# A change to a kernel

A Trainium2 kernel in Tile. Each change is traced through the code before it is run; then its result is given, and at the end why.

## The inputs

From the reference program:

~~~python
kernel_name = 'mk_gnn_preln_d1_gnn_r8_49c34e'
_drawn_inputs = setup_inputs
def setup_inputs(seed: int=0):
    np.random.seed(seed)
    _w = jnp.asarray
    def _rec_inputs():
        import jax
        import jax.numpy as jnp
        _gk = jax.random.key(seed)
        x = -0.000202 + 1 * jax.random.normal(jax.random.fold_in(_gk, 1), (12500, 128), jnp.float32)
        _s = jax.random.randint(jax.random.fold_in(_gk, 2), (200000,), 0, 12500, jnp.int32)
        _d = jax.random.randint(jax.random.fold_in(_gk, 3), (200000,), 0, 12500, jnp.int32)
        _loop = jnp.arange(12500, dtype=jnp.int32)
        src = jnp.concatenate([_s, _d, _loop])
        dst = jnp.concatenate([_d, _s, _loop])
        _o = jnp.argsort(dst, stable=True)
        src = src[_o]
        dst = dst[_o]
        edge_attr_64 = 0.000155561 + 1.00019 * jax.random.normal(jax.random.fold_in(_gk, 11), (412500, 64), jnp.float32)
        return (x, src, dst, edge_attr_64)
    x, src, dst, edge_attr_64 = _rec_inputs()
    def _L0_gnn_setup():
        import jax, jax.numpy as jnp
        import numpy as np
        N_NODES, N_EDGES = (6250, 75000)
        NODE_DIM, EDGE_DIM = (128, 64)
        H, HD = (4, 32)
        key = jax.random.key(seed)
        k = jax.random.split(key, 6)
        node_features = jax.random.normal(k[0], (N_NODES, NODE_DIM), jnp.float32)
        edge_indices = jax.random.randint(k[1], (2, N_EDGES), 0, N_NODES, jnp.int32)
        edge_features = jax.random.normal(k[2], (N_EDGES, EDGE_DIM), jnp.float32)
        W_node = jax.random.normal(k[3], (H * HD, NODE_DIM), jnp.float32) / np.sqrt(NODE_DIM).astype(np.float32)
        W_edge = jax.random.normal(k[4], (H * HD, EDGE_DIM), jnp.float32) / np.sqrt(EDGE_DIM).astype(np.float32)
        a = jax.random.normal(k[5], (H, 3 * HD), jnp.float32)
        return {'node_features': node_features, 'edge_indices': edge_indices, 'edge_features': edge_features, 'W_node': W_node, 'W_edge': W_edge, 'a': a}
    _L0_gnn_all = _L0_gnn_setup()
    _L0_gnn_in = {k: v for k, v in _L0_gnn_all.items() if k in ('W_node', 'W_edge', 'a')}
    del _L0_gnn_all
    return {'x': x, 'src': src, 'dst': dst, 'edge_attr_64': edge_attr_64, 'L0_gnn_W_node': _L0_gnn_in['W_node'], 'L0_gnn_W_edge': _L0_gnn_in['W_edge'], 'L0_gnn_a': _L0_gnn_in['a']}
def setup_inputs(seed=0):
    import zlib
    import numpy as np
    out = dict(_drawn_inputs(seed))
    spreads = {}
    factors = {}
    for name, (base, spread) in spreads.items():
        noise = np.random.default_rng([zlib.crc32(name.encode()), seed]).standard_normal(out[name].shape)
        drawn = base * np.exp(spread * noise) if base else spread * noise
        out[name] = jnp.asarray(drawn.astype(out[name].dtype))
    for name, factor in factors.items():
        out[name] = (out[name] * factor).astype(out[name].dtype)
    return out
~~~

## The kernel

This version passes the check below. Parts that the changes do not touch are left out, as marked.

~~~python
from contextlib import ExitStack
import concourse.bass as bass
import concourse.tile as tile
from concourse import mybir
from concourse.bass import ds
from concourse.masks import make_identity
from concourse._compat import with_exitstack
F32 = mybir.dt.float32
BF16 = mybir.dt.bfloat16
I32 = mybir.dt.int32
U8 = mybir.dt.uint8
AF = mybir.ActivationFunctionType
OP = mybir.AluOpType
AX = mybir.AxisListType
ENG = mybir.EngineType
P = 128
N = 12500
D = 128
E = 412500
K = 64
H = 4
HD = D // H
T = 7
CE = T * P
CT = 2 * T
NCH = -(-E // CE)
LAST = -(-(E - (NCH - 1) * CE) // P)
SB = 4
CB = 2 * SB - 1
NBT = -(-NCH // CB)
ALONE = 4
NSC = -(-(NCH + CB) // 2)
NC2 = NSC * 2
HALF = 4 * P
MB = 2
MC = MB * CB
W = 32
RING = 4
AHEAD = 4
EARLY = 4
NB = -(-N // P)
NQ = NB * (P // W)
GB = 7
XB = 9
LOOSE = 1
XS = 3
RAW = (T * CB, XB)
R = 2 * SB * H
NQT = P // R
AW = HD + 3
HB = HD + 1
HS = AW + 1
ROW = H * HS
RUN = 256
BUF = max(CE, MC * 2 * AW)
BANKS = 2
BIG = 2.0**100
ROWSEMS = 8
NODE = H * 4
LEVELS = 5
RINGS = 8192
EPS = 1e-5
WQ = 50
COUNTED = 24
FIRST = 2
NEXT = 3
HALFROW = 2 * HS
SPAN = NEXT * ROW + HALFROW
def tiles_of(c):
    return 0 if c >= NCH else T if c < NCH - 1 else LAST
def chunk_of(b):
    return min(b * CB, NCH)
def merges():
    pairs = [(b, b + MB - 1) for b in range(0, NBT - ALONE, MB)]
    return pairs + [(b, b) for b in range(len(pairs) * MB, NBT)]
def merge_of(b):
    return next((i, j) for i, j in merges() if i <= b <= j)
def chunks_of(first, last):
    return chunk_of(last + 1) - chunk_of(first)
def base_of(b):
    return sum(4 * n for _, n, behind in parts() if behind < b)
def parts():
    got, b0 = [], 0
    for n in [GB] * (NB // GB - 1) + [GB - GB // 2, GB // 2]:
        last = (b0 + n) * P + 2 * W
        b = next((b for _, b in merges() if chunk_of(b + 1) * CE * N >= last * E), NBT - 1)
        got.append((b0, n, b if b0 + n < NB else NBT - 1))
        b0 += n
    return got
def groups_of(n):
    if n <= 4:
        return [(0, n, 0)]
    return [(0, 4, 0), (n - 4, 4, n - 4)]
# ... lines 94 to 106 left out
):
    nc = tc.nc
    NG = -(-NC2 // P)
    const = ctx.enter_context(tc.tile_pool(name="const", bufs=1))
    dram = ctx.enter_context(tc.tile_pool(name="dram", bufs=1, space=bass.MemoryType.DRAM))
    padded = dram.tile([NB * P + 1, ROW], F32, name="table")
    table = padded[:NB * P, :]
    near = dram.tile([NB * P, H], F32, name="near")
    near_b = near.bitcast(U8).rearrange("n c -> (n c)")
    pens = dram.tile([NC2, CE + 1], F32, name="pens")
    ident = const.tile([P, P], F32, name="ident")
    make_identity(nc, ident)
    rsame = const.tile([P, W], F32, name="rsame")
    tsel = const.tile([P, P // W], F32, name="tsel")
    riota = const.tile([P, W], F32, name="riota")
    nc.gpsimd.iota(riota, pattern=[[1, W]], base=0, channel_multiplier=0,
                   allow_small_or_imprecise_dtypes=True)
    eps = const.tile([P, 1], F32, name="eps")
    nc.gpsimd.memset(eps, EPS)
    rcol = const.tile([P, 1], F32, name="rcol")
    pid_c = const.tile([P, 1], I32, name="pid_c")
    nc.gpsimd.iota(pid_c, pattern=[[0, 1]], base=0, channel_multiplier=1)
    floor = const.tile([P, NC2], F32, name="floor")
    acc = const.tile([P, WQ, AW], F32, name="acc")
    wall = const.tile([P, ROW], F32, name="wall")
    fresh = const.tile([P, 1], I32, name="fresh")
    lastm = const.tile([P, NC2, 2], U8, name="lastm")
    new = const.tile([P, NC2], F32, name="new")
    shared = const.tile([P, NC2], I32, name="shared")
    q0 = shared[0:1, :]
    q_rel = shared[W:W + 1, :]
    least_b = const.tile([1, NBT, CB + 1], I32, name="least_b")
    wa3 = const.tile([P, 2 * SB, R], F32, name="wa3")
    ext = const.tile([P, NG, 3], F32, name="ext")
    bad = const.tile([1, NC2], F32, name="bad")
    left_row = bad[:, :NSC]
    logits = const.tile([P, T, R], F32, name="logits")
    pen_sb = const.tile([R, 2, CE + 1], F32, name="pen_sb")
    total = const.tile([1, 1], I32, name="total")
    marks = const.tile([1, 3, NC2], F32, name="marks")
    lowest, highest, bases = (marks[:, k, :] for k in range(3))
    lw = const.tile([P, CB, W * H], F32, name="lw")
    power = const.tile([P, LEVELS], I32, name="power")
    for k in range(LEVELS):
        nc.vector.memset(power[:, k:k + 1], W >> (k + 1))
    gate = const.tile([P, 1], F32, name="gate")
    carry_m = const.tile([P, 1], F32, name="carry_m")
    carry = const.tile([P, AW - 1], F32, name="carry")
    def open_constants():
        nc.vector.memset(carry, 0.0)
        nc.vector.memset(carry_m, 0.0)
        nc.vector.memset(pen_sb, 0.0)
        nc.vector.memset(logits, 0.0)
    def set_constants():
# ... lines 161 to 166 left out
        for b in range(NBT):
            if b == NBT - 1 or base_of(b + 1) > base_of(b):
                c = chunk_of(b + 1) - 1
                nc.vector.memset(highest[:, c:c + 1], float(base_of(b) + WQ - 2))
        for at in sorted({base_of(b) for b in range(NBT)}):
            of = [b for b in range(NBT) if base_of(b) == at]
            nc.vector.memset(bases[:, chunk_of(of[0]):chunk_of(of[-1] + 1)], float(at))
    near_sems = [tc.alloc_semaphore(f"near{k}") for k in range(2)]
    near_done = [0, 0]
    late_sems, late_done = [tc.alloc_semaphore("late")], [0]
    pen_sems = [tc.alloc_semaphore(f"pen{k}") for k in range(2)]
    pen_done = [0, 0]
    row_sems = [tc.alloc_semaphore(f"rows{k}") for k in range(ROWSEMS)]
    row_done = [0] * ROWSEMS
    indices = ctx.enter_context(tc.tile_pool(name="indices", bufs=AHEAD))
    opening = ctx.enter_context(tc.tile_pool(name="ring0", bufs=1))
    second = ctx.enter_context(tc.tile_pool(name="ring1", bufs=1))
    def index(b):
        t = indices.tile([P, CB, 2, T], I32, name="ends")
        nc.sync.dma_start(t.rearrange("p q w t -> p (q w t)"), ends[:, chunk_of(b) * 2 * T:(chunk_of(b) + CB) * 2 * T])
        return t
    with (
        tc.manual_schedule(),
        tc.tile_pool(name="prep3", bufs=2) as p3,
        tc.tile_pool(name="prep1", bufs=1) as p1,
        tc.tile_pool(name="prep2", bufs=2) as p2,
        tc.tile_pool(name="prep_ps1", bufs=1, space=bass.MemoryType.PSUM) as pp1,
        tc.tile_pool(name="prep_ps", bufs=2, space=bass.MemoryType.PSUM) as pps,
    ):
        early = [index(0)]
        raw = [pool.tile([P, T * CB, ROW], F32, name="hs") for pool in (opening, second)]
        def gather_raw(k):
            for i in range(RAW[k]):
                nc.gpsimd.indirect_dma_start(
                    out=raw[k][:, i, :D], out_offset=None, in_=x[:, :],
                    in_offset=bass.IndirectOffsetOnAxis(ap=early[k][:, i % CB, 0, i // CB:i // CB + 1], axis=0))
        gather_raw(0)
        wn = p1.tile([P, D], F32, name="wn")
        nc.scalar.dma_start(wn, w_node)
        we = p1.tile([P, 2, K], F32, name="we")
        for s in range(2):
            nc.scalar.dma_start(we[:, s, :], w_edge)
        ac = p1.tile([P, 3], F32, name="ac")
        nc.scalar.dma_start(ac, a_col)
        first = p1.tile([P, 1], F32, name="first")
        nc.scalar.activation(first, eps, AF.Sqrt)
        pid = p1.tile([P, 1], I32, name="pid")
        nc.vector.tensor_copy(pid, pid_c)
        pr = p1.tile([P, 2], I32, name="pr")
        nc.vector.tensor_scalar(pr[:, 0:1], pid, W - 1, None, op0=OP.bitwise_and)
        nc.vector.tensor_scalar(pr[:, 1:2], pid, 5, None, op0=OP.arith_shift_right)
        prf = p1.tile([P, 2], F32, name="prf")
# ... lines 219 to 226 left out
        tn = p1.tile([P, NB, H], F32, name="tn")
        loaded = []
        def load_extents():
            for g in range(NG):
                n = min(P, NC2 - g * P)
                dch = p3.tile([P, XB, D], F32, name="xg", bufs=5).rearrange("p b d -> p (b d)")[:, :CE].bitcast(I32)
                nc.sync.dma_start(dch[:n, :], dstc[g * P:g * P + n, :])
                loaded.append(dch)
        def lines():
            t = p3.tile([P, XB, D], F32, name="xg", bufs=5).rearrange("p b d -> p (b d)")
            return t[:, :NC2], t[:, NC2:2 * NC2]
        def extent(g):
            n = min(P, NC2 - g * P)
            dch = loaded[g]
            pen = p3.tile([P, XB, ROW], F32, name="rows", bufs=4).rearrange("p b d -> p (b d)")[:, :CE + 1]
            rise = p3.tile([P, XB, D], F32, name="xg", bufs=5).rearrange("p b d -> p (b d)")[:, :CE - 1].bitcast(I32)
            nc.vector.memset(pen[:, ::CE], -BIG)
            for a, b in ((0, CE // 2), (CE // 2, CE - 1)):
                held = pps.tile([P, CE // 2], F32, name="pt", bufs=3)
# ... lines 246 to 252 left out
        class Rows:
            pass
        sizes = [XS, 2 * XS] + [XB] * 8 + [2 * XS, 2 * XS, XS, NB - 8 * XB - 8 * XS]
        def load_rows(b0, n):
            s = Rows()
            s.b0, s.n, s.rows = b0, n, None
            at = b0 - NB
            if at >= 0:
                s.rows = raw[0][:, at:at + n, :] if at < RAW[0] else raw[1][:, at - RAW[0]:at - RAW[0] + n, :]
                s.x = s.rows[:, :, :D]
                return parted(s)
            full = min(n, (N - b0 * P) // P)
            s.x = p3.tile([P, XB, D], F32, name="xg", bufs=5)
# ... lines 266 to 272 left out
        def parted(s):
            n = s.n
            s.stats = p2.tile([P, XB, 2, 3], F32, name="stats", bufs=5)
            s.units = []
            for i0 in range(0, n, XS):
                u = Rows()
                u.s, u.i0, u.m = s, i0, min(XS, n - i0)
                u.hn = u.hT = None
                s.units.append(u)
            return s
        def measure(u):
            s = u.s
            for i in range(u.i0, u.i0 + u.m):
                nc.vector.bn_stats(s.stats[:, i, :, :].rearrange("p a b -> p (a b)"), s.x[:, i, :])
        def combine(s):
            n = s.n
            tot = p2.tile([P, XB, 2], F32, name="tot", bufs=5)
            nc.vector.tensor_tensor(tot[:, :n, :], s.stats[:, :n, 0, 1:], s.stats[:, :n, 1, 1:], op=OP.add)
            dif = p2.tile([P, XB], F32, name="dif", bufs=5)
            nc.vector.tensor_tensor(dif[:, :n], s.stats[:, :n, 0, 1], s.stats[:, :n, 1, 1], op=OP.subtract)
            nc.vector.scalar_tensor_tensor(dif[:, :n], dif[:, :n], D / 4.0, dif[:, :n], op0=OP.mult, op1=OP.mult)
            nc.vector.tensor_tensor(dif[:, :n], dif[:, :n], tot[:, :n, 1], op=OP.add)
            s.mean2, s.var = tot[:, :n, 0], dif[:, :n]
        def root(s):
            n = s.n
            s.rstd = p2.tile([P, XB], F32, name="rstd", bufs=5)
            nc.scalar.activation(s.rstd[:, :n], s.var, AF.Sqrt, bias=eps, scale=1.0 / D)
        def deviate(s):
            n = s.n
            nc.vector.reciprocal(s.rstd[:, :n], s.rstd[:, :n])
            s.shift = p2.tile([P, XB], F32, name="shift", bufs=5)
            nc.vector.scalar_tensor_tensor(s.shift[:, :n], s.mean2, -0.5, s.rstd[:, :n], op0=OP.mult, op1=OP.mult)
        def of_vector(u):
            return (u.s.b0 + u.i0) // XS % 3 == 0 and u.m == XS
        def normalize(u, own):
            s = u.s
            if u.hn is None:
                u.hn = p2.tile([P, XS, D], F32, name="hn", bufs=4)
            for i in own:
                k = slice(u.i0 + i, u.i0 + i + 1)
                if i or not of_vector(u):
                    nc.scalar.activation(u.hn[:, i, :], s.x[:, k, :].rearrange("p b d -> p (b d)"), AF.Identity,
                                         scale=s.rstd[:, k], bias=s.shift[:, k])
                else:
                    nc.vector.tensor_scalar(u.hn[:, i, :], s.x[:, k, :].rearrange("p b d -> p (b d)"),
                                            s.rstd[:, k], s.shift[:, k], op0=OP.mult, op1=OP.add)
        def turn(u):
            u.pt = pps.tile([P, XS, P], F32, name="pt", bufs=3)
            for i in range(u.m):
                nc.tensor.transpose(u.pt[:, i, :], u.hn[:, i, :], ident)
        def keep_turned(u):
            u.hT = p2.tile([P, XS, P], F32, name="hT", bufs=5)
            nc.vector.tensor_scalar(u.hT[:, :u.m, :], u.pt[:, :u.m, :], 0.0, None, op0=OP.max)
        def project(u):
            u.ph = pps.tile([P, XS, ROW], F32, name="ph")
            for i in range(u.m):
                nc.tensor.matmul(u.ph[:, i, :], u.hT[:, i, :], wall, start=True, stop=True)
        def keep_rows(u):
            s = u.s
            if s.rows is None:
                s.rows = p3.tile([P, XB, ROW], F32, name="rows", bufs=4)
            rows = s.rows[:, u.i0:u.i0 + u.m, :]
            nc.scalar.copy(rows, u.ph[:, :u.m, :])
        def set_ones(u):
            rows = u.s.rows[:, u.i0:u.i0 + u.m, :]
            nc.vector.memset(rows.rearrange("p b (h k) -> p b h k", h=H)[:, :, :, HD:HD + 2], 1.0)
        def write(s):
            nc.scalar.dma_start(table[s.b0 * P:(s.b0 + s.n) * P, :].rearrange("(b p) c -> p b c", p=P),
                                s.rows[:, :s.n, :])
        def keep_logits(s):
            nc.vector.tensor_copy(tn[:, s.b0:s.b0 + s.n, :],
                                  s.rows[:, :s.n, :].rearrange("p b (h k) -> p b h k", h=H)[:, :, :, AW])
        def keep_near():
            pn = pp1.tile([P, H * P], F32, name="pn")[:NB, :].rearrange("p (h i) -> p h i", h=H)
            for h in range(H):
                nc.tensor.transpose(pn[:, h, :], tn[:, :, h], ident)
            turned = p1.tile([NB, P, H], F32, name="turned")
            nc.scalar.copy(turned.rearrange("b p h -> b h p"), pn)
            nc.sync.dma_start(near.rearrange("(b p) h -> b (p h)", p=P), turned.rearrange("b p h -> b (p h)"))
# ... lines 352 to 355 left out
        def load_next():
            s = load_rows(starts[len(groups)], sizes[len(groups)])
            groups.append(s)
            units.extend(s.units)
            if len(groups) == 3:
                early.append(index(1))
                gather_raw(1)
            if len(groups) == tables:
                early.extend(index(b) for b in range(2, AHEAD))
        class Step:
            def __init__(self, engine, busy, lag, behind, rank, emit):
                self.engine, self.busy, self.lag, self.behind, self.rank, self.emit = engine, busy, lag, behind, rank, emit
        def lead_in():
# ... lines 369 to 426 left out
        a_diag = p1.tile([P, 3, H], F32, name="a_diag")
        pw = pp1.tile([P, D], F32, name="pw")
        pa = pp1.tile([P, 2 * H], F32, name="pb")
        wall_h = wall.rearrange("p (h k) -> p h k", h=H)
        def prepare_wall():
            nc.vector.tensor_tensor(a_diag, ac[:, :, None].to_broadcast([P, 3, H]),
                                    tsel[:, None, :].to_broadcast([P, 3, H]), op=OP.mult)
            nc.tensor.transpose(pw, wn, ident)
            nc.tensor.matmul(pa, wn, a_diag[:, 0:2, :].rearrange("p j h -> p (j h)"), start=True, stop=True)
        def set_wall():
            nc.vector.tensor_copy(wall_h[:, :, :HD], pw.rearrange("p (h d) -> p h d", h=H))
            nc.vector.tensor_copy(wall_h[:, :, AW - 1], pa[:, :H])
            nc.vector.tensor_copy(wall_h[:, :, AW], pa[:, H:])
        def edge_matrix():
            pe = pp1.tile([P, H], F32, name="pw")
            nc.tensor.matmul(pe, we.rearrange("p s k -> p (s k)"), a_diag[:, 2, :], start=True, stop=True)
            for s in range(2):
                for j in range(CB):
                    c = 2 * j + s
                    at = (j + (j >= SB)) * R + (c if c < CB else c + 1) % (CB + 1) * H
                    if j == CB // 2:
                        at = CB // 2 * R + (c % CB * H + R if s else (CB - 1) * H)
                    nc.vector.tensor_copy(wa3.rearrange("p j r -> p (j r)")[s * K:(s + 1) * K, at:at + H],
                                          pe[s * K:(s + 1) * K, :])
        def chunk_ranges():
# ... lines 452 to 455 left out
            pb = [pp1.tile([P, H * P], F32, name="pn")[:, :NC2], pp1.tile([P, NC2], F32, name="pb")]
# ... lines 457 to 503 left out
    work = stack.enter_context(tc.tile_pool(name="work", bufs=1))
    rings = [opening, second] + [stack.enter_context(tc.tile_pool(name=f"ring{k}", bufs=1)) for k in range(2, RING)]
    ps = stack.enter_context(tc.tile_pool(name="ps", bufs=1, space=bass.MemoryType.PSUM))
    bank = ps.tile([P, 2 * T * R + W + GB * 4], F32, name="exr")
# ... lines 508 to 511 left out
    more_ps = ps.tile([P, 512], F32, name="more")
    bits_ps = more_ps[:, :LEVELS * T * CB].bitcast(I32).rearrange("p (k i) -> p k i", k=LEVELS)
    here_ps = more_ps[:, LEVELS * T * CB:LEVELS * T * CB + MC * 2].rearrange("p (c j) -> p c j", j=2)
    z_ps = ps.tile([4 * R, CE], F32, name="z")
    sums_ps = ps.tile([P, 4 * RUN], F32, name="pa")
    wide_ps = sums_ps.rearrange("p (g c) -> p g c", g=2)[:, :, :SPAN]
    summed = [0]
    def open_sums():
        summed[0] += 1
        at = summed[0] % 4 * RUN
        return sums_ps[:, at:at + RUN]
    nc.scalar.copy(rows_ps, riota)
    away = work.tile([P, CB * T], I32, name="away")
    pick = work.tile([P, T, CB, W * H // 2], F32, name="pick")
    class Batch:
        pass
    def load(s):
        odd = s.b % 2
        s.eft = work.tile([P, SB, CE], F32, name="eft")
        k0 = (s.c0 + odd) * K
        n = SB - odd
        nc.sync.dma_start(s.eft[:, :n, :], ef[k0:k0 + n * P, :].rearrange("(j p) e -> p j e", p=P))
    def load_near(s):
        _, at = nc.values_load_multi_w_load_instructions(
            least_b[0:1, s.b, :s.chunks], engines=[ENG.SP], min_val=0, max_val=(NB * P - W) * NODE,
            skip_runtime_bounds_check_because="a dst is at most N, and N + W at most NB * P")
        for i, v in enumerate(at):
            by_itself(nc.sync.dma_start(
                lw[:, i, :].bitcast(U8),
                near_b[ds(v, W * NODE)].rearrange("(o c) -> o c", o=1).to_broadcast([P, W * NODE])),
                f"near{s.b}", near_sems, near_done, s.b % 2)
    def spread(s):
        landed(nc.scalar, f"near{s.b}", near_sems, near_done, s.b % 2, lw[:, :, :])
        n = W * H // 2
        s.pick = pick
        if s.b == NBT - 1:
            s.pick = rings[NBT % RING].tile([P, T * CB, ROW], F32, name="hs").rearrange("p i c -> p (i c)")[
                :, :T * CB * n].rearrange("p (t q k) -> p t q k", t=T, q=CB)
        nc.scalar.copy(s.pick[:, :, :s.chunks, :], lw[:, None, :s.chunks, :n].to_broadcast([P, T, s.chunks, n]))
    def choose(s):
        nc.vector.tensor_tensor(
            away.rearrange("p (q t) -> p q t", t=T), s.ends[:, :, 1, :],
            floor[:, s.c0:s.c0 + CB, None].to_broadcast([P, CB, T]), op=OP.subtract)
        nc.vector.tensor_tensor(bits_ps, away[:, None, :].to_broadcast([P, LEVELS, CB * T]),
                                power[:, :, None].to_broadcast([P, LEVELS, CB * T]), op=OP.bitwise_and)
        for k in range(LEVELS):
            n = W * H >> (k + 1)
            bit = bits_ps[:, k, :].rearrange("p (q t) -> p t q", t=T)[:, :, :s.chunks]
            if k:
                more = s.pick[:, :, :s.chunks, n:2 * n]
            else:
                more = lw[:, None, :s.chunks, n:].to_broadcast([P, T, s.chunks, n])
            nc.vector.copy_predicated(s.pick[:, :, :s.chunks, :n], bit[:, :, :, None].to_broadcast([P, T, s.chunks, n]), more)
    def open_rows(s):
        if s.hs is not None:
            return
        s.hs = raw[s.b] if s.b < 2 else rings[s.b % RING].tile([P, T * CB, ROW], F32, name="hs")
    def clear_rows(s):
        s.tiles = []
        for t in range(T):
            for q in range(s.chunks):
                if t >= tiles_of(s.c0 + q):
                    nc.vector.memset(s.hs[:, t * CB + q, :], 0.0)
                if t < tiles_of(s.c0 + q) and t * CB + q >= (RAW[s.b] if s.b < 2 else 0):
                    s.tiles.append((t, q))
    def gather(s, behind=None):
        if behind is not None:
            hold = nc.gpsimd.memset(gate, 0.0)
            tc.add_manual_dep(hold.ins, behind.ins.name,
                              mybir.DependencyInfo(mybir.DependencyClass.Sync, mybir.DependencyReason.DATA))
        for t, q in s.tiles:
            load = nc.gpsimd.indirect_dma_start(
                out=s.hs[:, t * CB + q, :], out_offset=None, in_=table[:, :],
                in_offset=bass.IndirectOffsetOnAxis(ap=s.ends[:, q, 0, t:t + 1], axis=0))
            if s.b == NBT - 1 and t >= EARLY:
                by_itself(load, "late", late_sems, late_done, 0)
            else:
                by_itself(load, f"rows{s.b}", row_sems, row_done, s.b % ROWSEMS)
    def by_itself(load, group, sems, done, k):
        load.then_inc(sems[k], 16)
        done[k] += 16
        tc.add_to_no_dep_group(group, load.ins)
        tc.no_tile_sem_insts.add(load.ins.name)
    def landed(engine, group, sems, done, k, *what):
        wait = engine.wait_ge(sems[k], done[k], synchronizes=[engine.lower_ap(w) for w in what])
        if what:
            tc.declare_no_dep(wait.ins, group=group, reason="the semaphore counts these loads")
        tc.declare_fence(wait.ins, group=group)
        return wait.ins
    def load_pen(s):
        s.pen = pen_sb[:, s.b % 2, :]
        rows = pens[s.c0:s.c0 + CB, :]
        by_itself(nc.sync.dma_start(s.pen[:CB * H, :], rows[:, None, :].to_broadcast([CB, H, CE + 1])),
                  f"pen{s.b}", pen_sems, pen_done, s.b % 2)
    def own_half(s, product):
        tc.add_to_no_dep_group(f"z{s.b}", product.ins)
        return product
    def on_half(s, step):
        tc.declare_no_dep(step.ins, group=f"z{s.b + 1}", reason="the next batch has other partitions")
        tc.add_manual_dep(step.ins, s.made.ins.name, mybir.DependencyInfo(mybir.DependencyClass.Sync, mybir.DependencyReason.DATA))
    def begin(s):
        at = s.b % 4 * R
        s.z = z_ps[at:at + R, :]
        for part in (slice(0, HALF), slice(HALF, CE)):
            if s.b % 2 == 0:
                own_half(s, nc.tensor.matmul(z_ps[at:at + 2 * R, part], wa3[:, NEXT:NEXT + 2, :].rearrange("p j r -> p (j r)"),
                                             s.eft[:, NEXT, part], start=True, stop=False, skip_group_check=True))
            for j in range(NEXT):
                s.made = own_half(s, nc.tensor.matmul(
                    s.z[:, part], wa3[:, j + s.b % 2 * (SB + 1), :], s.eft[:, j, part],
                    start=False, stop=(j == NEXT - 1), skip_group_check=True))
    def mark(s):
        if s.b < NBT - 1:
            s.hot = work.tile([P, T, CB, W], F32, name="hot", bufs=2)
        else:
            s.hot = work.tile([P, SB, CE], F32, name="eft").rearrange("p j e -> p (j e)")[
                :, :T * CB * W].rearrange("p (t q r) -> p t q r", q=CB, r=W)
        dk = work.tile([P, CB * T], I32, name="dk")
        dst = s.ends[:, :, 1, :]
        nc.vector.tensor_scalar(dk.rearrange("p (q t) -> p q t", t=T), dst, W - 1, None, op0=OP.bitwise_and)
        far = work.tile([P, CB * T], F32, name="far")
        nc.vector.tensor_scalar(far, away, float(W), float(W), op0=OP.is_ge, op1=OP.mult)
        key = work.tile([P, T * CB], F32, name="key")
# ... lines 635 to 638 left out
    def weigh(s):
        last = EARLY * CB if s.b == NBT - 1 else T * CB
        s.fence = landed(nc.vector, f"rows{s.b}", row_sems, row_done, s.b % ROWSEMS,
               s.hs[:, RAW[1] if s.b == 1 else 0:last, :],
               *([s.ends[:, :, :, :]] if s.b < NBT - 1 else [])) if s.b else None
        open_weights(s)
        if s.b < NBT - 1:
            landed(nc.vector, f"pen{s.b}", pen_sems, pen_done, s.b % 2, s.pen)
        weigh_part(s, 0, EARLY if s.b == NBT - 1 else T)
    def open_weights(s):
        s.zst = work.tile([P, T, R], F32, name="zst")
        s.att = work.tile([P, BUF], F32, name="a")[:R, :CE]
        s.up = ps.tile([P, BANKS * 512], F32, name="up")[:R, :CE]
        s.m = work.tile([P, BUF], F32, name="m")[:R, :CE]
        s.both = work.tile([P, 2, T, R], F32, name="both")
    def weigh_part(s, t0, t1):
        zst, att, up, m, both = s.zst, s.att, s.up, s.m, s.both
        own = s.hs.rearrange("p (t q) (h k) -> p t q h k", t=T, h=H)[:, t0:t1, :s.chunks, :, AW - 1]
        e0, e1 = t0 * P, t1 * P
        def grouped(what, g):
            return what.rearrange("r (t g i) -> r g t i", g=NQT, i=R)[:, g, t0:t1, :]
        nc.vector.tensor_tensor(logits[:, t0:t1, :s.chunks * H].rearrange("p t (q h) -> p t q h", h=H),
                                own, s.pick[:, t0:t1, :s.chunks, :H], op=OP.add)
        nc.vector.transpose(zst[:, t0:t1, :].rearrange("p t i -> p (t i)"),
                            logits[:, t0:t1, :].rearrange("p t i -> p (t i)"))
        for g in range(NQT):
            on_half(s, nc.vector.tensor_tensor(grouped(up, g), grouped(s.z, g),
                                               zst[g * R:(g + 1) * R, t0:t1, :], op=OP.add))
        z = s.z[:, e0:e1]
        nc.vector.tensor_scalar(att[:, e0:e1], up[:, e0:e1], 0.2, None, op0=OP.mult)
        on_half(s, nc.vector.tensor_tensor(z, up[:, e0:e1], att[:, e0:e1], op=OP.max))
        on_half(s, nc.vector.tensor_tensor_scan(up[:, e0:e1], s.pen[:, e0:e1], z, 0.0, op0=OP.add, op1=OP.max))
        mp = m[:, e0:e1]
        nc.vector.tensor_tensor_scan(mp[:, ::-1], s.pen[:, e1:e0:-1], up[:, e0:e1][:, ::-1], 0.0, op0=OP.add, op1=OP.max)
        on_half(s, nc.vector.tensor_tensor(att[:, e0:e1], z, mp, op=OP.subtract))
        for g in range(NQT):
            nc.scalar.activation(both[g * R:(g + 1) * R, 0, t0:t1, :], grouped(att, g), AF.Exp)
        for g in range(NQT):
            nc.vector.scalar_tensor_tensor(both[g * R:(g + 1) * R, 1, t0:t1, :], grouped(s.pen[:, 1:], g), -1.0 / BIG,
                                           grouped(up, g), op0=OP.mult, op1=OP.mult)
        if t1 - t0 == T:
            nc.vector.transpose(both_ps.rearrange("p w t r -> p (w t r)"), both.rearrange("p w t r -> p (w t r)"))
        else:
            for w in range(2):
                nc.vector.transpose(both_ps[:, w, t0:t1, :].rearrange("p t r -> p (t r)"),
                                    both[:, w, t0:t1, :].rearrange("p t r -> p (t r)"))
        nc.vector.tensor_copy(own, both_ps[:, 1, t0:t1, :s.chunks * H].rearrange("p t (q h) -> p t q h", h=H))
    spans = ((0, EARLY), (EARLY, T))
    def sum_part(s, t0, t1):
        pa = open_sums()
        got = pa[:, :s.chunks * AW].rearrange("p (q d) -> p d q", d=AW)
        held = [min(tiles_of(s.c0 + q), t1) for q in range(s.chunks)]
        for q in range(s.chunks):
            if held[q] <= t0:
                nc.vector.memset(got[:, :, q], 0.0)
        for q in range(s.chunks):
            if held[q] > t0:
                multiply(s, q, t0, held[q])
                add_up(s, pa, q, t0, held[q])
        return got
    def first_part(s):
        landed(nc.vector, f"pen{s.b}", pen_sems, pen_done, s.b % 2, s.pen)
        nc.vector.memset(s.pen[:, EARLY * P:EARLY * P + 1], -BIG)
        s.breaks = work.tile([P, s.chunks, len(spans)], F32, name="breaks")
        nc.vector.memset(s.breaks, 0.0)
        nc.vector.tensor_copy(s.breaks[:, :, 0], new[:, s.c0:s.c0 + s.chunks])
        weigh(s)
        s.first = sum_part(s, *spans[0])
    def second_part(s):
        places = columns(s.c0, s.chunks)
        landed(nc.vector, "late", late_sems, late_done, 0, s.hs[:, EARLY * CB:, :], s.ends[:, :, :, :])
        open_weights(s)
        weigh_part(s, *spans[1])
        r = work.tile([P, AW * (MC + 1)], F32, name="r")
        r = r[:, :AW * (len(spans) * s.chunks + 1)].rearrange("p (d c) -> p d c", d=AW)
        nc.scalar.copy(r[:, :, 1::len(spans)], s.first)
        got = sum_part(s, *spans[1])
        wrap_up(s.b - 1)
        nc.scalar.copy(r[:, :, 2::len(spans)], got)
        return r, s.breaks, places
    def multiply(s, q, t0, t1):
        rows = s.hs.rearrange("p (t q) (h k) -> p q t h k", q=CB, h=H)[:, q, t0:t1, :, :HB]
        nc.vector.tensor_tensor(
            rows, rows, ex_ps[:, t0:t1, q * H:(q + 1) * H, None].to_broadcast([P, t1 - t0, H, HB]), op=OP.mult)
    def add_up(s, pa, q, t0, t1):
        for t in range(t0, t1):
            for h in range(H):
                scattered[s.b] = nc.tensor.matmul(
                    pa[h * W:(h + 1) * W, q * AW:(q + 1) * AW], s.hot[:, t, q, :],
                    s.hs[:, t * CB + q, h * HS:h * HS + AW],
                    start=(t == t0), stop=(t == t1 - 1), tile_position=(0, h * W))
    def scatter(s):
        flat = s.hs.rearrange("p i c -> p (i c)")
        blocks = flat.rearrange("p (t x k) -> p t x k", t=T, k=HS)
        for t0, t1 in ((0, FIRST), (FIRST, T)):
            rows = blocks[:, t0:t1, :, :HB]
            nc.vector.tensor_tensor(
                rows, rows, ex_ps[:, t0:t1, :CB * H, None].to_broadcast([P, t1 - t0, CB * H, HB]), op=OP.mult)
            for t in range(t0, t1):
                for g in range(2):
                    at = (t * CB + g * NEXT) * ROW + g * HALFROW
                    scattered[s.b] = nc.tensor.matmul(
                        wide_ps[:, g, :], s.hot[:, t, g * NEXT:g * NEXT + SB, :].rearrange("p q r -> p (q r)"),
                        flat[:, at:at + SPAN], start=(t == 0), stop=(t == T - 1))
                    if s.fence:
                        tc.declare_no_dep(scattered[s.b].ins, s.fence, reason="DVE's products are behind that wait")
    merged, scattered = {}, {}
    def collect(s):
        first, last = merge_of(s.b)
        n = chunks_of(first, last)
        if s.b == first:
            r = work.tile([P, AW * (MC + 1)], F32, name="r")
            merged[first] = r[:, :AW * (n + 1)].rearrange("p (d c) -> p d c", d=AW),
        r = merged[first][0].rearrange("p d c -> p c d")
        at = 1 + s.c0 - chunk_of(first)
# ... lines 754 to 760 left out
    def near_columns():
        nc.vector.tensor_tensor(q_rel[:, :NCH], q0[:, :NCH], bases[:, :NCH], op=OP.subtract)
        nc.vector.tensor_scalar(q_rel[:, :NCH], q_rel[:, :NCH], 0.0, float(WQ - 2), op0=OP.max, op1=OP.min)
    def shift_sums(n, done, engine):
        keep = min(WQ - 4 * n, NQ - 4 * done)
        nc.vector.tensor_copy(acc[:, :keep, :], acc[:, 4 * n:4 * n + keep, :])
        engine.memset(acc[:, keep:, :], 0.0)
    def columns(c, k):
        _, got = nc.values_load_multi_w_load_instructions(
            q_rel[0:1, c:c + k], engines=[ENG.DVE], min_val=0, max_val=WQ - 2,
            skip_runtime_bounds_check_because="near_columns keeps them from 0 to WQ - 2")
        return got
    def merge(c0, count, r, breaks=None, got=None):
# ... lines 774 to 778 left out
        up = ps.tile([P, BANKS * 512], F32, name="up")
# ... lines 780 to 782 left out
        run = work.tile([P, MC + 1], F32, name="run")
        nc.vector.tensor_copy(run[:, 0:1], carry_m)
        mc = work.tile([P, MC], F32, name="mc")
# ... lines 786 to 790 left out
        dif = work.tile([P, 2, MC], F32, name="dif")
# ... lines 792 to 805 left out
        val = work.tile([P, CE], F32, name="up")[:, :flat].rearrange("p (d c) -> p d c", d=AW - 1)
# ... lines 807 to 823 left out
    def count_windows():
        far = work.tile([P, NG], I32, name="far")
        nc.vector.tensor_tensor(far, ext[:, :, 2], ext[:, :, 0], op=OP.subtract)
        nc.vector.tensor_scalar(far, far, 5, None, op0=OP.arith_shift_right)
        more = work.tile([P, NG], F32, name="more")
        nc.vector.tensor_copy(more, far)
        row = more_ps[:1, :NC2]
        for g in range(NG):
            n = min(P, NC2 - g * P)
            nc.tensor.matmul(row[:, g * P:g * P + n], more[:n, g:g + 1], ident[:n, :n], start=True, stop=True)
        return row
    def add_windows(row):
        both = work.tile([1, NC2], F32, name="both")
        nc.vector.tensor_tensor(both, row, bad, op=OP.add)
        late_f = work.tile([1, 1], F32, name="late_f")
# ... lines 839 to 843 left out
        sum_f = work.tile([1, 1], F32, name="sum_f")
        nc.vector.tensor_reduce(sum_f, left_row, AX.X, OP.add)
        nc.vector.tensor_tensor(both, q0, lowest, op=OP.is_lt)
        more_f = work.tile([1, 1], F32, name="more_f")
# ... lines 848 to 854 left out
    held_x = {}
    def by_head(what, b0, n):
        return what[:, 4 * b0 * HD:4 * (b0 + n) * HD].rearrange("p (q d) -> p q d", d=HD)
    def load_part(pool, b0, n, xg=None):
        if xg is None:
            xg = pool.tile([P, GB * 4, HD], F32, name="xg")
        nc.sync.dma_start(xg[:, :4 * n, :], by_head(xh, b0, n))
        return xg
    def finish(pool, em, b0, n, sums):
# ... lines 864 to 868 left out
        rest = pool.tile([P, GB * 4], F32, name="rest")[:, :n * 4]
# ... lines 870 to 873 left out
        wgt = pool.tile([P, BUF], F32, name="a")[:, :GB * 4 * HD].rearrange("p (q d) -> p q d", d=HD)
# ... lines 875 to 878 left out
        def store():
            nc.sync.dma_start(by_head(out, b0, n), xg[:, :4 * n, :])
        return store
    batches = {}
    def batch(b):
        if b not in batches:
            s = batches[b] = Batch()
            s.b = b
            s.hs = None
            s.c0 = chunk_of(b)
            s.chunks = chunk_of(b + 1) - s.c0
        return batches[b]
    stores = []
    def close(s):
        first, last = merge_of(s.b)
        if s.b != last:
            return
        put_together(first, last)
        if last != NBT - 2:
            wrap_up(last)
    def put_together(first, last):
        merge(chunk_of(first), chunks_of(first, last), *merged.pop(first))
    def wrap_up(last):
        for b0, n, behind in parts():
            if behind == last:
                at = 4 * b0 - base_of(last)
                stores.append(finish(work, em_ps, b0, n, acc[:, at:at + 4 * n, :]))
        if last < NBT - 1 and base_of(last + 1) > base_of(last):
            shift_sums((base_of(last + 1) - base_of(last)) // 4, base_of(last + 1) // 4,
                       nc.gpsimd if last == NBT - 2 else nc.vector)
    with tc.manual_schedule():
# ... lines 910 to 986 left out
        kept = rings[(NBT - 2) % RING].tile([P, T * CB, ROW], F32, name="hs").rearrange("p i c -> p (i c)")[
            :, :GB * D].rearrange("p (q d) -> p q d", d=HD)
        for b0, n, behind in parts():
# ... lines 990 to 998 left out
    work = stack.enter_context(tc.tile_pool(name="rest", bufs=1))
    ps = stack.enter_context(tc.tile_pool(name="rest_ps", bufs=1, space=bass.MemoryType.PSUM))
    everything = work.tile([P, NQ * AW], F32, name="everything")
    full = everything.rearrange("p (q d) -> p q d", d=AW)
    def window():
        down = work.tile([1, NSC], F32, name="down")
        nc.gpsimd.iota(down, pattern=[[-1, NSC]], base=NSC, channel_multiplier=0,
                       allow_small_or_imprecise_dtypes=True)
        neg_big = work.tile([P, 1], F32, name="neg_big")
        nc.vector.memset(neg_big, -BIG)
        ones = work.tile([1, P], F32, name="ones")
        nc.vector.memset(ones, 1.0)
        rsum = work.tile([P, P // W, W], F32, name="rsum")
        nc.vector.tensor_copy(rsum, rsame[:, None, :].to_broadcast([P, P // W, W]))
        tn = work.tile([P, NB, H], F32, name="tn")
        nc.sync.dma_start(tn, near.rearrange("(b p) h -> p b h", p=P))
        tq = work.tile([P, NQ], F32, name="tq")
        for s in range(P // W):
            ptn = ps.tile([P, NB], F32, name="pz")
# ... lines 1018 to 1022 left out
        zero = work.tile([P, 1], F32, name="zero")
# ... lines 1024 to 1026 left out
        hit = work.tile([1, NSC], F32, name="hit")
        nc.vector.scalar_tensor_tensor(hit, left_row, 0.0, down, op0=OP.is_gt, op1=OP.mult)
        first = work.tile([1, 1], F32, name="first")
        nc.vector.tensor_reduce(first, hit, AX.X, OP.max)
        sel = work.tile([1, NSC], F32, name="sel")
        nc.vector.tensor_scalar(sel, down, first, None, op0=OP.is_equal)
        got = work.tile([1, 3], F32, name="got")
        lows = ps.tile([P, 512], F32, name="pz")[:1, :NC2]
# ... lines 1035 to 1037 left out
        base = work.tile([1, NC2], F32, name="base")
        nc.vector.tensor_scalar(base, lows, -float(W), None, op0=OP.add)
        rows = [base.rearrange("p (s c) -> p s c", c=2)[:, :, c] for c in range(2)]
# ... lines 1041 to 1044 left out
        start = work.tile([1, 2], F32, name="start")
        nc.vector.scalar_tensor_tensor(start, got[:, 0:1].to_broadcast([1, 2]), float(W), got[:, 1:3],
                                       op0=OP.mult, op1=OP.add)
        none = work.tile([1, 1], F32, name="none")
        nc.vector.tensor_scalar(none, first, 0.0, 1e6, op0=OP.is_equal, op1=OP.mult)
        nc.vector.tensor_scalar(start, start, none, None, op0=OP.add)
        vals = work.tile([1, 3], I32, name="vals")
        nc.vector.tensor_scalar(first, first, -1.0, float(NSC), op0=OP.mult, op1=OP.add)
        nc.vector.tensor_scalar(vals[:, 0:1], first, float(NSC - 1), None, op0=OP.min)
        low = work.tile([1, 2], F32, name="low")
# ... lines 1055 to 1060 left out
        eft = work.tile([P, CE], F32, name="eft")
        nc.sync.dma_start(eft, ef.rearrange("(s p) e -> s p e", p=P)[ds(sc, 1), :, :].rearrange("o p e -> p (o e)"))
        by_step = ends.rearrange("p (s c w t) -> p s c w t", c=2, w=2, t=T)
        src_w = work.tile([P, CT], I32, name="src_w")
        dw = work.tile([P, CT], I32, name="dst_w")
# ... lines 1066 to 1068 left out
        hs = work.tile([P, CT, ROW], F32, name="hs")
# ... lines 1070 to 1074 left out
        pst = ps.tile([P, 2], F32, name="pz")
        nc.tensor.matmul(pst, ones, start, start=True, stop=True)
        stc = work.tile([P, 2], F32, name="stc")
        nc.vector.tensor_copy(stc, pst)
        rel = work.tile([P, 2, T], F32, name="rel")
        nc.vector.tensor_tensor(rel, dw.rearrange("p (c t) -> p c t", c=2),
                                stc[:, :, None].to_broadcast([P, 2, T]), op=OP.subtract)
        far = work.tile([P, 2, T], F32, name="far")
# ... lines 1083 to 1086 left out
        key_w = work.tile([P, CT], F32, name="key_w")
        nc.vector.tensor_tensor(key_w, far.rearrange("p c t -> p (c t)"), dw, op=OP.add)
        sti = work.tile([P, 2], I32, name="sti")
        nc.vector.tensor_copy(sti, stc)
        nc.vector.tensor_scalar(sti, sti, W - 1, None, op0=OP.bitwise_and)
        rem = work.tile([P, 2], F32, name="rem")
        nc.vector.tensor_copy(rem, sti)
        mask = work.tile([P, 2, 2], F32, name="mask")
        nc.vector.tensor_scalar(mask[:, :, 0], rem, rcol, None, op0=OP.is_le)
        nc.vector.tensor_scalar(mask[:, :, 1], rem, rcol, None, op0=OP.is_gt)
        hmask = work.tile([P, 2, H, 2], F32, name="hmask")
        nc.vector.tensor_tensor(hmask, mask[:, :, None, :].to_broadcast([P, 2, H, 2]),
                                tsel[:, None, :, None].to_broadcast([P, 2, H, 2]), op=OP.mult)
        hot = work.tile([P, CT, W], F32, name="hot")
        nc.vector.tensor_tensor(hot, riota[:, None, :].to_broadcast([P, CT, W]),
                                key_w[:, :, None].to_broadcast([P, CT, W]), op=OP.is_equal)
        pen = work.tile([P, CT, W], F32, name="pen")
        nc.scalar.activation(pen, hot, AF.Identity, scale=BIG, bias=neg_big)
        pz = ps.tile([P, CE], F32, name="pz2")
        for part in (slice(0, HALF), slice(HALF, CE)):
            nc.tensor.matmul(pz[:W, part], wa3[:, 0, :], eft[:, part], start=True, stop=True)
        ze = work.tile([W, CE], F32, name="ze")
        nc.vector.tensor_copy(ze, pz[:W, :])
        pzt = ps.tile([P, T, W], F32, name="pz")
        for t in range(T):
            nc.tensor.transpose(pzt[:, t, :], ze[:, t * P:(t + 1) * P], ident[:W, :W])
        z = work.tile([P, CT, H], F32, name="z")
# ... lines 1114 to 1118 left out
        pt = ps.tile([P, 4, P], F32, name="pt")
# ... lines 1120 to 1122 left out
        hot_t = work.tile([P, 4, P], F32, name="hot_t")
        nc.scalar.copy(hot_t, pt)
        fade = work.tile([P, 2, 2], F32, name="fade")
        d = work.tile([P, 2, 2, H, 2], F32, name="d")
        for c in range(2):
            g = work.tile([P, T, H, W], F32, name="g")
# ... lines 1129 to 1131 left out
            pg = ps.tile([P, T * P], F32, name="pg")
            for i in range(T):
                nc.tensor.transpose(pg[:, i * P:(i + 1) * P], g[:, i, :, :].rearrange("p h r -> p (h r)"), ident)
            zmax = work.tile([P, 1], F32, name="zmax")
# ... lines 1136 to 1138 left out
            u = work.tile([P, 2], F32, name="u")
            nc.vector.scalar_tensor_tensor(u, tt, zmax, mask[:, c, :], op0=OP.add, op1=OP.mult)
            tm = work.tile([P, 2, 2], F32, name="tm")
# ... lines 1142 to 1148 left out
        dr = work.tile([P, 2, 2 * H], F32, name="dr")
        nc.vector.tensor_reduce(dr, d.rearrange("p c k h j -> p c (k h) j"), AX.X, OP.add)
        pe = ps.tile([P, CT + 2, 2 * H], F32, name="pe")
# ... lines 1152 to 1154 left out
        bd = work.tile([P, 2, 4, 2 * H], F32, name="bd")
# ... lines 1156 to 1162 left out
        att = work.tile([P, CT, H], F32, name="att")
# ... lines 1164 to 1169 left out
        pa = ps.tile([P, 2, ROW], F32, name="pa")
        pas = work.tile([P, 2, ROW], F32, name="pas")
        t2 = ps.tile([P, 2, AW], F32, name="pt")
# ... lines 1173 to 1185 left out
        for c in range(2):
            sums = full[:, ds(q[c], 2), :AW - 1]
            t3 = work.tile([P, 2, AW - 1], F32, name="t3")
# ... lines 1189 to 1193 left out
        rest = work.tile([1, 1], F32, name="left")
        nc.vector.tensor_reduce(rest, left_row, AX.X, OP.max)
        done = work.tile([1, 1], I32, name="done")
        nc.vector.tensor_scalar(done, rest, 0.0, None, op0=OP.is_le)
        rounds = nc.values_load(done[0:1, 0:1], min_val=0, max_val=1)
        with tc.For_i(0, rounds, 1):
            for b0, n, behind in parts():
                if behind == NBT - 1:
                    held_x[b0] = load_part(work, b0, n, kept)
                store = finish(work, ps.tile([P, GB * 4], F32, name="pz"), b0, n,
# ... lines 1204 to 1211 left out
def kernel(x, src, dst, edge_attr_64, L0_gnn_W_node, L0_gnn_W_edge, L0_gnn_a):
# ... lines 1213 to 1215 left out
    def padded(v, fill):
        full = np.full((NC2 * CE,) + v.shape[1:], fill, v.dtype)
        full[:E] = v
        return full
# ... lines 1220 to 1238 left out
    args = [nc.dram_tensor(f"in_{k}", v.shape, mybir.dt.from_np(v.dtype), kind="ExternalInput").ap()
            for k, v in arrays.items()]
    args.append(nc.dram_tensor("out_0", (P, NQ * HD), F32, kind="ExternalOutput").ap())
# ... lines 1242 to 1246 left out
~~~

## The check

Each version is built for the chip and then run in the instruction-level simulator with its race detector on. The run must end, and the outputs must be finite and agree with the reference within bounds. A version can fail by a data race, a semaphore race, a deadlock, NaN or inf, wrong values, a read of memory that it has not written, or a refusal by the build. The simulator fills memory that was never written with NaN and refuses most reads of bytes that still belong to an earlier tile. Tile gives a tile its slot at its first write; tiles of one tag take their slots in the order in which the code first writes them, while other ready work may be reordered; a deadlock over slots is found when the kernel is built.

## Change 1, to the kernel above

~~~diff
--- before.py
+++ after.py
@@ -60,6 +60,7 @@
 LEVELS = 5
 RINGS = 8192
 EPS = 1e-5
+OPEN = 5
 WQ = 50
 COUNTED = 24
 FIRST = 2
@@ -173,11 +174,11 @@
             nc.vector.memset(bases[:, chunk_of(of[0]):chunk_of(of[-1] + 1)], float(at))
     near_sems = [tc.alloc_semaphore(f"near{k}") for k in range(2)]
     near_done = [0, 0]
-    late_sems, late_done = [tc.alloc_semaphore("late")], [0]
     pen_sems = [tc.alloc_semaphore(f"pen{k}") for k in range(2)]
     pen_done = [0, 0]
     row_sems = [tc.alloc_semaphore(f"rows{k}") for k in range(ROWSEMS)]
-    row_done = [0] * ROWSEMS
+    ready = tc.alloc_semaphore("ready")
+    issued, closing, told = [], {}, {}
     indices = ctx.enter_context(tc.tile_pool(name="indices", bufs=AHEAD))
     opening = ctx.enter_context(tc.tile_pool(name="ring0", bufs=1))
     second = ctx.enter_context(tc.tile_pool(name="ring1", bufs=1))
@@ -185,6 +186,45 @@
         t = indices.tile([P, CB, 2, T], I32, name="ends")
         nc.sync.dma_start(t.rearrange("p q w t -> p (q w t)"), ends[:, chunk_of(b) * 2 * T:(chunk_of(b) + CB) * 2 * T])
         return t
+    def apart(load, group, sem):
+        load.then_inc(sem, 16)
+        tc.add_to_no_dep_group(group, load.ins)
+        tc.no_tile_sem_insts.add(load.ins.name)
+    def by_itself(load, group, sems, done, k):
+        apart(load, group, sems[k])
+        done[k] += 16
+    def waits(engine, group, sem, value, *what):
+        wait = engine.wait_ge(sem, value, synchronizes=[engine.lower_ap(w) for w in what])
+        if what:
+            tc.declare_no_dep(wait.ins, group=group, reason="the semaphore counts these loads")
+        tc.declare_fence(wait.ins, group=group)
+        return wait.ins
+    def landed(engine, group, sems, done, k, *what):
+        return waits(engine, group, sems[k], done[k], *what)
+    def gather_tile(group, rows, of, at):
+        n = len(issued)
+        sem = None
+        if n >= OPEN:
+            nc.gpsimd.wait_ge(*issued[n - OPEN])
+            behind = closing.get(n - OPEN)
+            if behind is not None:
+                sem = ready
+                told[behind] = len(told) + 1
+        load = nc.gpsimd.indirect_dma_start(
+            out=rows, out_offset=None, in_=of[:, :], in_offset=bass.IndirectOffsetOnAxis(ap=at, axis=0),
+            engine_sem=sem)
+        apart(load, group, row_sems[n % ROWSEMS])
+        issued.append((row_sems[n % ROWSEMS], 16 * (n // ROWSEMS + 1)))
+        for k in [k for k, v in closing.items() if v == group]:
+            del closing[k]
+        closing[n] = group
+    def gathered(group, *what):
+        if group in told:
+            return waits(nc.vector, group, ready, told[group], *what)
+        n = next(k for k, v in closing.items() if v == group)
+        for i in range(n - OPEN + 1, n):
+            nc.vector.wait_ge(*issued[i])
+        return waits(nc.vector, group, *issued[n], *what)
     with (
         tc.manual_schedule(),
         tc.tile_pool(name="prep3", bufs=2) as p3,
@@ -197,9 +237,7 @@
         raw = [pool.tile([P, T * CB, ROW], F32, name="hs") for pool in (opening, second)]
         def gather_raw(k):
             for i in range(RAW[k]):
-                nc.gpsimd.indirect_dma_start(
-                    out=raw[k][:, i, :D], out_offset=None, in_=x[:, :],
-                    in_offset=bass.IndirectOffsetOnAxis(ap=early[k][:, i % CB, 0, i // CB:i // CB + 1], axis=0))
+                gather_tile(f"raw{k}{i // XB}", raw[k][:, i, :D], x, early[k][:, i % CB, 0, i // CB:i // CB + 1])
         gather_raw(0)
         wn = p1.tile([P, D], F32, name="wn")
         nc.scalar.dma_start(wn, w_node)
@@ -258,7 +296,9 @@
             s.b0, s.n, s.rows = b0, n, None
             at = b0 - NB
             if at >= 0:
-                s.rows = raw[0][:, at:at + n, :] if at < RAW[0] else raw[1][:, at - RAW[0]:at - RAW[0] + n, :]
+                k, i = (0, at) if at < RAW[0] else (1, at - RAW[0])
+                s.rows = raw[k][:, i:i + n, :]
+                gathered(f"raw{k}{i // XB}", s.rows, *([early[k][:, :, :, :]] if i + n == RAW[k] else []))
                 s.x = s.rows[:, :, :D]
                 return parted(s)
             full = min(n, (N - b0 * P) // P)
@@ -580,24 +620,8 @@
             tc.add_manual_dep(hold.ins, behind.ins.name,
                               mybir.DependencyInfo(mybir.DependencyClass.Sync, mybir.DependencyReason.DATA))
         for t, q in s.tiles:
-            load = nc.gpsimd.indirect_dma_start(
-                out=s.hs[:, t * CB + q, :], out_offset=None, in_=table[:, :],
-                in_offset=bass.IndirectOffsetOnAxis(ap=s.ends[:, q, 0, t:t + 1], axis=0))
-            if s.b == NBT - 1 and t >= EARLY:
-                by_itself(load, "late", late_sems, late_done, 0)
-            else:
-                by_itself(load, f"rows{s.b}", row_sems, row_done, s.b % ROWSEMS)
-    def by_itself(load, group, sems, done, k):
-        load.then_inc(sems[k], 16)
-        done[k] += 16
-        tc.add_to_no_dep_group(group, load.ins)
-        tc.no_tile_sem_insts.add(load.ins.name)
-    def landed(engine, group, sems, done, k, *what):
-        wait = engine.wait_ge(sems[k], done[k], synchronizes=[engine.lower_ap(w) for w in what])
-        if what:
-            tc.declare_no_dep(wait.ins, group=group, reason="the semaphore counts these loads")
-        tc.declare_fence(wait.ins, group=group)
-        return wait.ins
+            late = s.b == NBT - 1 and t >= EARLY
+            gather_tile("late" if late else f"rows{s.b}", s.hs[:, t * CB + q, :], table, s.ends[:, q, 0, t:t + 1])
     def load_pen(s):
         s.pen = pen_sb[:, s.b % 2, :]
         rows = pens[s.c0:s.c0 + CB, :]
@@ -638,7 +662,7 @@
                                 key[:, :, None].to_broadcast([P, T * CB, W]), op=OP.is_equal)
     def weigh(s):
         last = EARLY * CB if s.b == NBT - 1 else T * CB
-        s.fence = landed(nc.vector, f"rows{s.b}", row_sems, row_done, s.b % ROWSEMS,
+        s.fence = gathered(f"rows{s.b}",
                s.hs[:, RAW[1] if s.b == 1 else 0:last, :],
                *([s.ends[:, :, :, :]] if s.b < NBT - 1 else [])) if s.b else None
         open_weights(s)
@@ -706,7 +730,7 @@
         s.first = sum_part(s, *spans[0])
     def second_part(s):
         places = columns(s.c0, s.chunks)
-        landed(nc.vector, "late", late_sems, late_done, 0, s.hs[:, EARLY * CB:, :], s.ends[:, :, :, :])
+        gathered("late", s.hs[:, EARLY * CB:, :], s.ends[:, :, :, :])
         open_weights(s)
         weigh_part(s, *spans[1])
         r = work.tile([P, AW * (MC + 1)], F32, name="r")
~~~

### Trace

1. The diff, hunk by hunk.
- `OPEN = 5` is new.
- `late_sems` and `row_done` go; a semaphore `ready` and the Python records `issued`, `closing`, `told` come. `row_sems` keeps its eight semaphores.
- New helpers: `apart`, `waits`, `gather_tile`, `gathered`; `by_itself` and `landed` move up.
- `gather_raw` uses `gather_tile` with groups `raw{k}{i // XB}`.
- `load_rows` calls `gathered` on the raw rows, and on `early[k]` at the last piece.
- `gather` uses `gather_tile` with groups `rows{b}` or `late`.
- `weigh` and `second_part` wait by `gathered`.
No tile, tag, bank or shape changes.

2. Sizes. `CE` = 896 and `NCH` = 461, since 460·896 = 412160 leaves 340 edges and `LAST` = 3. `CB` = 7, `NBT` = 66, and the last batch starts at chunk 455 with 6 chunks. `RAW` = (49, 9). `NB` = 98.

3. First gathers by hand. Gathers 0 to 4 wait for nothing and use semaphores 0 to 4, value 16. Gather 5 waits for `issued[0]` = (sem 0, 16). Gather 8 reuses sem 0, after gather 5's wait for gather 0 and its own for gather 3. Its record is (sem 0, 32). Gather 13 waits for `issued[8]`. Can sem 0 reach 32 through other increments? Only gathers 0 and 8 have touched it, and gather 0 was complete before 8 was issued. Gather 16, the next user, follows gather 13's wait. The Trainium skill's DMA page warns that two transfers in flight on one semaphore can fill each other's count. Here the next user of a semaphore is n + 8, while the wait for n stands before n + 5. At most five gathers are open, on five different semaphores.

4. A middle trip: n = 1000 uses sem 0 with value 16·126 = 2016. Gather 1005 waits for it; gather 1008 comes later. The final count is near 3223 tiles plus 58 raw gathers, about 411 uses per semaphore or about 6600, against about 6500 when 66 batches of up to 49 tiles shared eight semaphores. No materially larger value arises.

5. Does waiting for one gather prove its whole group landed? DMA completion is not FIFO. When gather n carries `engine_sem=ready`, the Pool queue has passed the waits for every gather up to n−5, because each earlier gather had its own `nc.gpsimd.wait_ge(*issued[n - OPEN])`. So the mark proves the group and everything older, whatever order the five open ones finish in. The mark does not depend on gather n's own data. `engine_sem` is distinct from the `then_inc` completion count; its builder is not printed, so its exact rule is taken from the call's evident use.

6. Are `ready` values exact? The right side of `told[behind] = len(told) + 1` gives 1, 2, 3 in issue order, one per carrying gather. Group `raw00` closes at n=8, so gather 13 carries 1. `raw01` closes at 17, so gather 22 carries 2. `raw04` closes at 44 and gather 49 carries 5; `raw05` has the four tiles 45..48 and gather 53 carries 6. Both 49 and 53 belong to `gather_raw(1)`, called at the third group, well before the raw rows at `at >= 0`. A group shorter than five loses nothing: `closing` holds both 44 and 48. One in-order queue raises `ready`, so value v can be met only after the v-th mark.

7. Could `closing` name a group too early? Each gather deletes the key of its own group and sets `closing[n]`. Within a group n−5 has been deleted already, so `closing.get` returns None. Only the last tile of an ended group is found.

8. The branch without a mark: `raw10` is gathers 49..57, and gather 62 is a table gather, possibly not emitted yet. `gathered` then waits for 53, 54, 55, 56 and finally 57. Gathers 49..52 were proved on Pool before 54..57 were issued, so the DVE waits inherit that. `late` is the same case: five full chunks by three tiles = 15 gathers at the end, the last five waited for separately, older ones covered by the chain. `rows65` has 20 + 3 = 23 tiles, and the fifth late gather carries its mark. The index `n - OPEN + 1` is never negative here.

9. Deadlock: can DVE wait for a mark behind a Pool `hold` that needs later DVE work? `told` is filled only when the carrying gather was already emitted, and its `behind.ins.name` names an instruction that exists. Pool's own `nc.gpsimd.wait_ge` waits only for older gathers. Every edge runs backward in emission order under `manual_schedule`, so there is no cycle.

10. Raw rows now lack Tile's own semaphores. Who protects the readers? `gathered(f"raw{k}{i // XB}", s.rows, ...)` precedes `s.x`, and DVE's `bn_stats` follows it. ScalarE's `normalize` needs `s.rstd` and `s.shift`, both derived from those statistics. `keep_rows` comes later still. The pieces must match the XB grouping; the extension of `sizes` for raw rows is in left-out lines and is not guessed.

11. Reuse of index tiles. `early[0]` is synchronized when i+n == 49, after the waits for the previous raw groups; batch 0 has no table gather, so `if s.b else None` loses nothing. `early[1]` is synchronized at 9 and again with `rows1` in `weigh`. In batch 65 `s.ends` is released by the `late` wait only. Writes to `raw[1]` from row 9 on are covered by `s.hs[:, RAW[1]:last]`.

12. Removed waits: `landed` on `row_sems` and `late_sems` had two callers, and both now call `gathered`. `s.fence` still receives the returned `wait.ins`, and PE's `declare_no_dep` still rests on the DVE products behind it. Near and pen loads keep their counts through `by_itself`.

13. Weighing. No printed line gives a fault. The riskiest access is the read of a batch's rows after one `ready` mark, closed by the per-gather `nc.gpsimd.wait_ge(*issued[n - OPEN])`. What remains open is how `engine_sem` is treated by the builder and detector, and the unseen raw sizes. The forecast is a pass.

Verdict before the run: it passes the check (chance of passing: 82 in 100).

### Result

The version passed the check. It also gave the right result on a Trainium2 chip.

## Why change 1 passed

A near version failed with a semaphore race:

~~~text
SemaphoreRace: Pool (I-149) waits for semaphore $105 rows0 >= 16, which can be met by Pool (I-134) (incremented it to 16) and also by Pool (I-146) (incremented it to 80): on hardware the wait may pass after either.
~~~

From that version to this one (the hunks that bear on the fault; 4 others are left out):

~~~diff
--- before.py
+++ after.py
@@ -188,21 +187,43 @@
         nc.sync.dma_start(t.rearrange("p q w t -> p (q w t)"), ends[:, chunk_of(b) * 2 * T:(chunk_of(b) + CB) * 2 * T])
         return t
-    def by_itself(load, group, sems, done, k):
-        load.then_inc(sems[k], 16)
-        done[k] += 16
+    def apart(load, group, sem):
+        load.then_inc(sem, 16)
         tc.add_to_no_dep_group(group, load.ins)
         tc.no_tile_sem_insts.add(load.ins.name)
-    def landed(engine, group, sems, done, k, *what):
-        wait = engine.wait_ge(sems[k], done[k], synchronizes=[engine.lower_ap(w) for w in what])
+    def by_itself(load, group, sems, done, k):
+        apart(load, group, sems[k])
+        done[k] += 16
+    def waits(engine, group, sem, value, *what):
+        wait = engine.wait_ge(sem, value, synchronizes=[engine.lower_ap(w) for w in what])
         if what:
             tc.declare_no_dep(wait.ins, group=group, reason="the semaphore counts these loads")
         tc.declare_fence(wait.ins, group=group)
         return wait.ins
-    def in_turn():
-        if len(issued) >= OPEN:
-            nc.gpsimd.wait_ge(*issued[-OPEN])
-    def counted(load, group, sems, done, k):
-        by_itself(load, group, sems, done, k)
-        issued.append((sems[k], done[k]))
+    def landed(engine, group, sems, done, k, *what):
+        return waits(engine, group, sems[k], done[k], *what)
+    def gather_tile(group, rows, of, at):
+        n = len(issued)
+        sem = None
+        if n >= OPEN:
+            nc.gpsimd.wait_ge(*issued[n - OPEN])
+            behind = closing.get(n - OPEN)
+            if behind is not None:
+                sem = ready
+                told[behind] = len(told) + 1
+        load = nc.gpsimd.indirect_dma_start(
+            out=rows, out_offset=None, in_=of[:, :], in_offset=bass.IndirectOffsetOnAxis(ap=at, axis=0),
+            engine_sem=sem)
+        apart(load, group, row_sems[n % ROWSEMS])
+        issued.append((row_sems[n % ROWSEMS], 16 * (n // ROWSEMS + 1)))
+        for k in [k for k, v in closing.items() if v == group]:
+            del closing[k]
+        closing[n] = group
+    def gathered(group, *what):
+        if group in told:
+            return waits(nc.vector, group, ready, told[group], *what)
+        n = next(k for k, v in closing.items() if v == group)
+        for i in range(n - OPEN + 1, n):
+            nc.vector.wait_ge(*issued[i])
+        return waits(nc.vector, group, *issued[n], *what)
     with (
         tc.manual_schedule(),
@@ -217,10 +238,5 @@
         def gather_raw(k):
             for i in range(RAW[k]):
-                in_turn()
-                load = nc.gpsimd.indirect_dma_start(
-                    out=raw[k][:, i, :D], out_offset=None, in_=x[:, :],
-                    in_offset=bass.IndirectOffsetOnAxis(ap=early[k][:, i % CB, 0, i // CB:i // CB + 1], axis=0))
-                g = k * -(-RAW[0] // XB) + i // XB
-                counted(load, f"raw{g}", row_sems, row_done, g)
+                gather_tile(f"raw{k}{i // XB}", raw[k][:, i, :D], x, early[k][:, i % CB, 0, i // CB:i // CB + 1])
         gather_raw(0)
         wn = p1.tile([P, D], F32, name="wn")
@@ -607,12 +621,6 @@
                               mybir.DependencyInfo(mybir.DependencyClass.Sync, mybir.DependencyReason.DATA))
         for t, q in s.tiles:
-            in_turn()
-            load = nc.gpsimd.indirect_dma_start(
-                out=s.hs[:, t * CB + q, :], out_offset=None, in_=table[:, :],
-                in_offset=bass.IndirectOffsetOnAxis(ap=s.ends[:, q, 0, t:t + 1], axis=0))
-            if s.b == NBT - 1 and t >= EARLY:
-                counted(load, "late", late_sems, late_done, 0)
-            else:
-                counted(load, f"rows{s.b}", row_sems, row_done, s.b % ROWSEMS)
+            late = s.b == NBT - 1 and t >= EARLY
+            gather_tile("late" if late else f"rows{s.b}", s.hs[:, t * CB + q, :], table, s.ends[:, q, 0, t:t + 1])
     def load_pen(s):
         s.pen = pen_sb[:, s.b % 2, :]
~~~

The rule, stated by the message and matched by the Trainium skill's DMA page, is that a wait must not be satisfiable by a different transfer's increments that are ordered neither after the wait nor after the increments it counted.

The near version counted the first nine raw gathers on one semaphore: `g` is 0 for `i` from 0 to 8, and `counted(load, f"raw{g}", row_sems, row_done, g)` raises `rows0`. With `OPEN` = 5, the sixth gather's `in_turn()` waits for `issued[-OPEN]`, which is `rows0 >= 16`. Five gathers are then in flight on `rows0`, bringing it to 80 in all. The message names exactly that: I-134 makes 16, I-146 makes 80, and the wait in I-149 may follow either.

This version uses `row_sems[n % ROWSEMS]` with the value `16 * (n // ROWSEMS + 1)`. At most gathers n-4 to n are open, on five different semaphores out of eight. Gather n+8 is the next user of gather n's semaphore, and `nc.gpsimd.wait_ge(*issued[n - OPEN])` has waited for gather n before gather n+5. Each value therefore has one source.

The kernel before the change had no such wait inside a group of table gathers: it waited for the full total, `done[k]`, which needs every gather counted so far. Its raw gathers were left to Tile's own semaphores. Group completion now goes by `ready`, one mark per closed group from the Pool queue, or by direct waits on the last five gathers.

The trace in hindsight. The forecast was right. Step 3 decided it: five open gathers, eight semaphores, and the wait for n before its semaphore is used again. Steps 5 to 8 carry that to whole groups.

Step 4 is false in "near 3223 tiles plus 58 raw gathers, about 411 uses per semaphore or about 6600". The 58 are among the 3223 tiles (460 · 7 + 3), so a semaphore has at most 403 uses and ends at no more than 6448; the conclusion stands.

Step 5 took the rule of `engine_sem` from "the call's evident use", a guess; the pass shows that the builder and the detector accept it here. Steps 9 and 10 lean on left-out lines for the call order and the raw piece sizes; the pass settles both for this kernel.

To carry over. When a change adds waits for single DMAs out of a stream, check that any other DMA's increment of the same semaphore is ordered after the wait or after the increments that the wait counted: here the number open does not exceed the number of rotating semaphores, and the wait for one transfer stands before the next use of its semaphore.
